# A change to a kernel

A Trainium2 kernel in Tile for eight cores. Each change is traced through the code before it is run; then its result is given, and at the end why.

## The reference

~~~python
import numpy as np
import jax
import jax.numpy as jnp
def _softmax(x, axis=-1):
    return jax.nn.softmax(x, axis=axis)
def _gelu(x):
    return jax.nn.gelu(x, approximate=True)
def _silu(x):
    return jax.nn.silu(x)
def _sigmoid(x):
    return jax.nn.sigmoid(x)
def _layernorm(x, axis=-1, eps=1e-05):
    m = jnp.mean(x, axis=axis, keepdims=True)
    v = jnp.var(x, axis=axis, keepdims=True)
    return (x - m) / jnp.sqrt(v + eps)
def _scatter_add(tgt, idx, src, axis=0):
    return tgt.at[idx].add(src)
def _segment_sum(src, seg, n):
    return jax.ops.segment_sum(src, seg, n)
kernel_name = 'mk_seq_postln_d1_jaxref_r8_ab09dc'
def setup_float32(seed: int=0):
    np.random.seed(seed)
    _w = jnp.asarray
    def _L0_attn_setup():
        import jax, jax.numpy as jnp
        import numpy as np
        EPS = 1e-06
        H = 16
        def rmsnorm(x, w):
            return x * jax.lax.rsqrt(jnp.mean(x * x, axis=-1, keepdims=True) + EPS) * w
        def l2norm(x):
            return x * jax.lax.rsqrt(jnp.sum(x * x, axis=-1, keepdims=True) + EPS)
        def delta_rule(q, k, v, beta):
            B, S, Hh, dk = q.shape
            dv = v.shape[-1]
            qt = jnp.moveaxis(q, 1, 0)
            kt = jnp.moveaxis(k, 1, 0)
            vt = jnp.moveaxis(v, 1, 0)
            bt = jnp.moveaxis(beta, 1, 0)
            def step(Sm, inp):
                qi, ki, vi, bi = inp
                Sk = jnp.einsum('bhkv,bhk->bhv', Sm, ki)
                upd = ki[..., :, None] * (vi - Sk)[..., None, :]
                Sm = Sm + bi[..., None, None] * upd
                oi = jnp.einsum('bhkv,bhk->bhv', Sm, qi)
                return (Sm, oi)
            S0 = jnp.zeros((B, Hh, dk, dv), q.dtype)
            _, out = jax.lax.scan(step, S0, (qt, kt, vt, bt))
            return jnp.moveaxis(out, 0, 1)
        key = jax.random.key(0)
        ks = jax.random.split(key, 12)
        B, S, D, F = (2, 256, 128, 512)
        std = 0.02
        inp = {'hidden_states': jax.random.normal(ks[0], (B, S, D), jnp.float32), 'Wq': jax.random.normal(ks[1], (D, D), jnp.float32) * std, 'Wk': jax.random.normal(ks[2], (D, D), jnp.float32) * std, 'Wv': jax.random.normal(ks[3], (D, D), jnp.float32) * std, 'Wb': jax.random.normal(ks[4], (D, H), jnp.float32) * std, 'Wo': jax.random.normal(ks[5], (D, D), jnp.float32) * std, 'ln1': jnp.ones((D,), jnp.float32), 'ln2': jnp.ones((D,), jnp.float32), 'Wg': jax.random.normal(ks[6], (D, F), jnp.float32) * std, 'Wu': jax.random.normal(ks[7], (D, F), jnp.float32) * std, 'Wd': jax.random.normal(ks[8], (F, D), jnp.float32) * std}
        return inp
    _L0_attn_in = _L0_attn_setup()
    def _L0_ffn_setup():
        import jax, jax.numpy as jnp
        import numpy as np
        FP8_MAX = 448.0
        key = jax.random.key(0)
        k_x, k_w, k_b = jax.random.split(key, 3)
        B, S, IN, OUT = (4, 1024, 128, 128)
        x = jax.random.normal(k_x, (B, S, IN), dtype=jnp.float32)
        w_fp32 = jax.random.normal(k_w, (OUT, IN), dtype=jnp.float32)
        weight_fp8 = w_fp32.astype(jnp.float8_e4m3fn).astype(jnp.float32)
        bias = jax.random.normal(k_b, (OUT,), dtype=jnp.float32)
        input_scale = jnp.ones((1,), dtype=jnp.float32)
        weight_scale = jnp.ones((1,), dtype=jnp.float32)
        return {'x': x, 'weight_fp8': weight_fp8, 'bias': bias, 'input_scale': input_scale, 'weight_scale': weight_scale}
    _L0_ffn_in = _L0_ffn_setup()
    _d = {'L0_attn_hidden_states': _L0_attn_in['hidden_states'], 'L0_attn_Wq': _L0_attn_in['Wq'], 'L0_attn_Wk': _L0_attn_in['Wk'], 'L0_attn_Wv': _L0_attn_in['Wv'], 'L0_attn_Wb': _L0_attn_in['Wb'], 'L0_attn_Wo': _L0_attn_in['Wo'], 'L0_attn_ln1': _L0_attn_in['ln1'], 'L0_attn_ln2': _L0_attn_in['ln2'], 'L0_attn_Wg': _L0_attn_in['Wg'], 'L0_attn_Wu': _L0_attn_in['Wu'], 'L0_attn_Wd': _L0_attn_in['Wd'], 'L0_ffn_weight_fp8': _L0_ffn_in['weight_fp8'], 'L0_ffn_bias': _L0_ffn_in['bias'], 'L0_ffn_input_scale': _L0_ffn_in['input_scale'], 'L0_ffn_weight_scale': _L0_ffn_in['weight_scale']}
    _x0 = _d['L0_attn_hidden_states']
    _d['L0_attn_hidden_states'] = jax.random.normal(jax.random.fold_in(jax.random.key(0), 1), (16, 512, 128), dtype=_x0.dtype)
    del _x0
    return _d
def reference_float32(L0_attn_hidden_states, L0_attn_Wq, L0_attn_Wk, L0_attn_Wv, L0_attn_Wb, L0_attn_Wo, L0_attn_ln1, L0_attn_ln2, L0_attn_Wg, L0_attn_Wu, L0_attn_Wd, L0_ffn_weight_fp8, L0_ffn_bias, L0_ffn_input_scale, L0_ffn_weight_scale):
    def _L0_attn_ref(hidden_states, Wq, Wk, Wv, Wb, Wo, ln1, ln2, Wg, Wu, Wd):
        import jax, jax.numpy as jnp
        import numpy as np
        EPS = 1e-06
        H = 16
        def rmsnorm(x, w):
            return x * jax.lax.rsqrt(jnp.mean(x * x, axis=-1, keepdims=True) + EPS) * w
        def l2norm(x):
            return x * jax.lax.rsqrt(jnp.sum(x * x, axis=-1, keepdims=True) + EPS)
        def delta_rule(q, k, v, beta):
            B, S, Hh, dk = q.shape
            dv = v.shape[-1]
            qt = jnp.moveaxis(q, 1, 0)
            kt = jnp.moveaxis(k, 1, 0)
            vt = jnp.moveaxis(v, 1, 0)
            bt = jnp.moveaxis(beta, 1, 0)
            def step(Sm, inp):
                qi, ki, vi, bi = inp
                Sk = jnp.einsum('bhkv,bhk->bhv', Sm, ki)
                upd = ki[..., :, None] * (vi - Sk)[..., None, :]
                Sm = Sm + bi[..., None, None] * upd
                oi = jnp.einsum('bhkv,bhk->bhv', Sm, qi)
                return (Sm, oi)
            S0 = jnp.zeros((B, Hh, dk, dv), q.dtype)
            _, out = jax.lax.scan(step, S0, (qt, kt, vt, bt))
            return jnp.moveaxis(out, 0, 1)
        B, S, D = hidden_states.shape
        dk = D // H
        x = rmsnorm(hidden_states, ln1)
        q = l2norm(jax.nn.silu(x @ Wq).reshape(B, S, H, dk))
        k = l2norm(jax.nn.silu(x @ Wk).reshape(B, S, H, dk))
        v = jax.nn.silu(x @ Wv).reshape(B, S, H, dk)
        beta = jax.nn.sigmoid(x @ Wb)
        o = delta_rule(q, k, v, beta).reshape(B, S, D)
        h = hidden_states + o @ Wo
        y = rmsnorm(h, ln2)
        h = h + jax.nn.silu(y @ Wg) * (y @ Wu) @ Wd
        return h
    def _L0_ffn_ref(x, weight_fp8, bias, input_scale, weight_scale):
        import jax, jax.numpy as jnp
        import numpy as np
        FP8_MAX = 448.0
        x_q = jnp.clip(x / input_scale, -FP8_MAX, FP8_MAX)
        x_dq = x_q.astype(jnp.float8_e4m3fn).astype(x.dtype) * input_scale
        w_dq = weight_fp8 * weight_scale
        out = jnp.einsum('bsi,oi->bso', x_dq, w_dq) + bias
        return out
    x = L0_attn_hidden_states
    x = _layernorm(x + _L0_attn_ref(x, L0_attn_Wq, L0_attn_Wk, L0_attn_Wv, L0_attn_Wb, L0_attn_Wo, L0_attn_ln1, L0_attn_ln2, L0_attn_Wg, L0_attn_Wu, L0_attn_Wd), axis=-1)
    x = _layernorm(x + _L0_ffn_ref(x, L0_ffn_weight_fp8, L0_ffn_bias, L0_ffn_input_scale, L0_ffn_weight_scale), axis=-1)
    return x
_drawn_inputs = setup_float32
def setup_float32(seed=0):
    import zlib
    import numpy as np
    out = dict(_drawn_inputs(seed))
    spreads = {'L0_attn_ln1': (1.0, 0.6), 'L0_attn_ln2': (1.0, 0.6)}
    factors = {'L0_attn_Wq': 3.12,
     'L0_attn_Wk': 3.108,
     'L0_attn_Wv': 3.086,
     'L0_attn_Wb': 8.0,
     'L0_attn_Wo': 3.096,
     'L0_attn_Wg': 3.544,
     'L0_attn_Wu': 3.528,
     'L0_attn_Wd': 3.534}
    for name, (base, spread) in spreads.items():
        noise = np.random.default_rng([zlib.crc32(name.encode()), seed]).standard_normal(out[name].shape)
        drawn = base * np.exp(spread * noise) if base else spread * noise
        out[name] = jnp.asarray(drawn.astype(out[name].dtype))
    for name, factor in factors.items():
        out[name] = (out[name] * factor).astype(out[name].dtype)
    return out
def setup_inputs():
    return {k: jnp.asarray(v).astype(jnp.bfloat16) for k, v in setup_float32(0).items()}
def reference(**inputs):
    out = reference_float32(**{k: v.astype(jnp.float32) for k, v in inputs.items()})
    return jax.tree.map(lambda v: v.astype(jnp.bfloat16), out)
~~~

## The kernel

This version passes the check below. Lines that stand in the diff are not repeated here, as marked.

~~~python
import ml_dtypes
import numpy as np
from concourse import mybir
import concourse.bass as bass
OP = mybir.AluOpType
AF = mybir.ActivationFunctionType
AX = mybir.AxisListType
PE, ACT, DVE, POOL = (getattr(mybir.EngineType, n) for n in ("PE", "Activation", "DVE", "Pool"))
BF = mybir.dt.bfloat16
FH = mybir.dt.float16
F32 = mybir.dt.float32
# ... lines 12 to 18 stand in the diff
PN = 120 * C
QN = 144 * C
def input_shard_spec():
    return {"L0_attn_hidden_states": (("core_a", "core_b", "hbm"), None, None)}
def _consts():
    p = np.arange(128)
    eye = np.eye(128, dtype=np.float32)
    blk = (p[:, None] // 8 == p[None, :] // 8).astype(np.float32)
    i4 = (p[:, None] % 32 == np.arange(32)[None, :]).astype(np.float32)
    sm = ((p[:, None] // 8) % 4 == np.arange(32)[None, :] // 8).astype(np.float32)
    pm = (p[:, None] // 32 == np.arange(128)[None, :] // 32).astype(np.float32)
    cm = (p[:, None] % 8 == np.arange(8)[None, :]).astype(np.float32)
    ck = np.repeat(cm, 128, axis=1)
    qm = (p[:, None] // 32 == np.arange(4)[None, :]).astype(np.float32)
    first = np.concatenate([eye, blk, i4, sm, pm, -eye], 1)
    return first.astype(ml_dtypes.bfloat16), ck.astype(ml_dtypes.bfloat16), np.concatenate([cm, qm], 1)
def kernel(tc, ins, outs):
    nc = tc.nc
    ve, sc, pe, gp, sy = nc.vector, nc.scalar, nc.tensor, nc.gpsimd, nc.sync
    i = {k.replace("L0_", ""): v for k, v in ins.items()}
    cmat, cmask, cvec = _consts()
    cmat_d, cmask_d, cvec_d = (nc.inline_tensor(a, name=n) for a, n in ((cmat, "cmat"), (cmask, "cmask"), (cvec, "cvec")))
    with tc.sbuf_pool(name="sb", bufs=1) as sb, tc.sbuf_pool(name="wk", bufs=2) as wk, \
            tc.psum_pool(name="mm", bufs=4) as pmm, tc.psum_pool(name="big", bufs=1) as pbig:
        def tl(name, shape, dt=FH, tag=None):
            return sb.tile(shape, dt, name=name, tag=tag or name)
        def mm(dt=F32):
            return pmm.tile([128, 512], dt, name="mm", tag="mm")
# ... lines 47 to 54 stand in the diff
        gp.dma_start(out=CB[:], in_=cmat_d[:, :])
        def load(name, shape, src, eng, dt=BF):
            t = tl(name, shape, dt)
            eng.dma_start(out=t[:], in_=src)
            return t
        wk_ = load("wk_", [128, 128], i["attn_Wk"][:, :], sy)
        ln1 = load("ln1", [128, 1], i["attn_ln1"][:].unsqueeze(1), gp)
        wq = load("wq", [128, 128], i["attn_Wq"][:, :], sy)
        wb = load("wb", [128, 16], i["attn_Wb"][:, :], gp)
        wv = load("wv", [128, 128], i["attn_Wv"][:, :], sy)
        CV = load("CV", [128, 12], cvec_d[:, :], sy, F32)
        CK = load("CK", [128, 1024], cmask_d[:, :], sy)
        ln2 = load("ln2", [128, 1], i["attn_ln2"][:].unsqueeze(1), sy)
        wo = load("wo", [128, 128], i["attn_Wo"][:, :], sy)
        wg = load("wg", [128, 512], i["attn_Wg"][:, :], sy)
        wu = load("wu", [128, 512], i["attn_Wu"][:, :], sy)
        wd = load("wd", [128, 4, 128], i["attn_Wd"].rearrange("(j p) d -> p j d", p=128), sy)
        w8 = load("w8", [128, 128], i["ffn_weight_fp8"][:, :], sy)
        bias = load("bias", [128, 128], i["ffn_bias"][:].unsqueeze(0).to_broadcast([128, 128]), sy)
        isc = load("isc", [128, 1], i["ffn_input_scale"][:].unsqueeze(0).to_broadcast([128, 1]), sy)
        wsc = load("wsc", [128, 1], i["ffn_weight_scale"][:].unsqueeze(0).to_broadcast([128, 1]), sy)
        def const(name, v, n=1):
            t = tl(name, [128, n], F32)
            ve.memset(t[:], v)
            return t
        eps6, half, warm = const("eps6", 1e-6), const("half", -0.5, 4), const("warm", 0.0)
        sc.activation(warm[:], eps6[:], AF.Sqrt)
        hot = tl("hot", [128, 512], BF)
        ve.memset(hot[:], 0.0)
        spin = mm()
        for _ in range(10):
            pe.matmul(spin[:], lhsT=hot[:, :128], rhs=hot[:], start=True, stop=True)
        l1f, l2f, isf, iinv, osc = (tl(n, [128, 1], F32) for n in ("l1f", "l2f", "isf", "iinv", "osc"))
        CH = tl("CH", [128, 576])
        ve.tensor_copy(CH[:], CB[:])
        CKH = tl("CKH", [128, 8, 128])
        idh, oneh, i4h, smh = CH[:, 0:128], CH[:, 128:256], CH[:, 256:288], CH[:, 288:320]
        padm, nidh = CH[:, 320:448].rearrange("p (g k) -> p g k", g=4), CH[:, 448:576]
        idb, oneb = CB[:, 0:128], CB[:, 128:256]
        ve.tensor_copy(l1f[:], ln1[:])
        wbx = tl("wbx", [128, 16, 8], BF)
        w8T = tl("w8T", [128, 128], BF)
        def late_params():
            gp.tensor_copy(CKH[:].rearrange("p c d -> p (c d)"), CK[:])
            ve.tensor_copy(l2f[:], ln2[:])
            ve.tensor_copy(isf[:], isc[:])
            ve.reciprocal(iinv[:], isf[:])
            ve.tensor_tensor(osc[:], isf[:], wsc[:], OP.mult)
            pw = mm(BF)
            pe.transpose(pw[:, 0:128], w8[:], idb)
            sc.copy(w8T[:], pw[:, 0:128])
        def rsqrt(out, v, eps, scale, n, name):
            u = tl(name, [128, n], F32)
# ... lines 108 to 324 stand in the diff
            sc.copy(U[:], ou[:, 0])
            yield
# ... lines 327 to 333 stand in the diff
                if k % 2:
# ... lines 335 to 341 stand in the diff
            for j in range(2):
                pe.matmul(ph[:, 128 * j:128 * j + 128], lhsT=oT[:, j], rhs=wo[:], start=(j == 0), stop=True, skip_group_check=True)
            h = j2(buf("h"))
            ve.tensor_tensor(h, j2(ph[:, :256]), xs, OP.add)
            ss, r2 = tl(f"ssh{b}{hh}", [128, 2], F32), tl(f"r2{b}{hh}", [128, 2], F32)
            for j in range(2):
                sqx = wk.tile([128, 128], BF, name="sqx")
                sc.activation(sqx[:], h[:, j, :], AF.Square, accum_out=ss[:, j:j + 1])
            yield
            rsqrt(r2[:], ss[:], 1e-6, 1.0 / 128, 2, f"r2u{b}{hh}")
            hx = j2(buf("hx"))
            gp.tensor_tensor(hx, h, xs, OP.add)
            yield
            y = j2(buf("y"))
            pt = mm(FH)
            for j in range(2):
                sc.activation(y[:, j, :], h[:, j, :], AF.Copy, scale=r2[:, j:j + 1])
                pe.transpose(pt[:, 128 * j:128 * j + 128], y[:, j, :], idh)
            yT = buf("yT")
            sc.activation(yT, pt[:, :256], AF.Copy, scale=l2f[:])
            yield
            a = buf("a").rearrange("p (f t) -> p f t", f=4)
            for f in range(4):
                pg = mm()
                pe.matmul(pg[:, :256], lhsT=wg[:, 128 * f:128 * f + 128], rhs=yT, start=True, stop=True)
                pe.matmul(pg[:, 256:], lhsT=wu[:, 128 * f:128 * f + 128], rhs=yT, start=False, stop=True, skip_group_check=True)
                sg = wk.tile([128, 256], F32, name="sg", tag=f"sg{b}")
                sc.activation(sg[:], pg[:, :256], AF.Silu)
                ve.tensor_tensor(a[:, f, :], pg[:, 256:], sg[:], OP.mult)
                yield
            pd = mm()
            for j in range(2):
                for f in range(4):
                    pe.matmul(pd[:, 128 * j:128 * j + 128], lhsT=a[:, f, 128 * j:128 * j + 128], rhs=wd[:, f, :],
                              start=(j == 0 and f == 0), stop=True, skip_group_check=True)
            z = j2(buf("z"))
            ve.tensor_tensor(z, j2(pd[:, :256]), hx, OP.add)
            yield
            def moments(z, name, inv=None):
                st, mv, rs, nm = (tl(f"{name}{q}{b}{hh}", [128, 2] + n, F32) for q, n in (("st", [6]), ("mv", [2]), ("rs", []), ("nm", [])))
                for j in range(2):
                    ve.bn_stats(st[:, j, :], z[:, j, :])
                for j in range(2):
                    ve.bn_aggr(mv[:, j, :], st[:, j, :])
                rsqrt(rs[:], mv[:, :, 1], 1e-5, 1.0, 2, f"{name}u{b}{hh}")
                if inv is not None:
                    ve.tensor_scalar(rs[:], rs[:], inv, None, OP.mult)
                ve.scalar_tensor_tensor(nm[:], mv[:, :, 0], -1.0, rs[:], OP.mult, OP.mult)
                return rs, nm
            rs, nm = moments(z, "l1", iinv[:])
            yield
            x1 = j2(buf("x1"))
            for j in range(2):
                sc.activation(x1[:, j, :], z[:, j, :], AF.Identity, scale=rs[:, j:j + 1], bias=nm[:, j:j + 1])
            xc, ex, xq = buf("xc"), buf("ex"), buf("xq")
            ve.tensor_scalar(xc, buf("x1"), 448.0, -448.0, OP.min, OP.max)
            ve.tensor_scalar(ex.bitcast(I32), xc.bitcast(I32), 0x7F800000, None, OP.bitwise_and)
            ve.tensor_scalar(ex, ex, 2.0 ** -6, 1.5 * 2.0 ** 20, OP.max, OP.mult)
            ve.tensor_tensor(xc, xc, ex, OP.add)
            ve.tensor_tensor(xq, xc, ex, OP.subtract)
            xb1 = j2(buf("xb1"))
            gp.tensor_scalar(xb1, x1, isf[:], 0.0, OP.mult, OP.add)
            gp.tensor_tensor(xb1, xb1, bias[:].unsqueeze(1).to_broadcast([128, 2, 128]), OP.add)
            yield
            pt = mm(FH)
            for j in range(2):
                pe.transpose(pt[:, 128 * j:128 * j + 128], xq[:, 128 * j:128 * j + 128], idh)
            xqT = buf("xqT")
            sc.copy(xqT, pt[:, :256])
            po = mm()
            for j in range(2):
                pe.matmul(po[:, 128 * j:128 * j + 128], lhsT=xqT[:, 128 * j:128 * j + 128], rhs=w8T[:],
                          start=(j == 0), stop=True, skip_group_check=True)
            z2 = j2(buf("z2"))
            ve.scalar_tensor_tensor(z2, j2(po[:, :256]), osc[:], xb1, OP.mult, OP.add)
            yield
            rs, nm = moments(z2, "l2")
            yield
            for j in range(2):
# ... lines 421 to 427 stand in the diff
                cc.wait_inc(recv, 16, acquire=[ev[:]])
            for b in range(NB):
                (sy if b else sc).dma_start(out=ov[hh, b], in_=ev[:, :, 256 * b:256 * b + 256])
        def run(gens):
            gens = list(gens)
            while gens:
# ... lines 434 to 500 stand in the diff
        gather(1)
~~~

## The check

Each version is built for the chip and then run in the instruction-level simulator with its race detector on. The run must end, and the outputs must be finite and agree with the reference within bounds. A version can fail by a data race, a semaphore race, a deadlock, NaN or inf, wrong values, a read of memory that it has not written, or a refusal by the build. The simulator fills memory that was never written with NaN and refuses most reads of bytes that still belong to an earlier tile. Tile gives a tile its slot at its first write; tiles of one tag take their slots in the order in which the code first writes them, while other ready work may be reordered; a deadlock over slots is found when the kernel is built.

## Change 1, to the kernel above

~~~diff
--- before.py
+++ after.py
@@ -12,7 +12,7 @@
 I32 = mybir.dt.int32
 NB = 2
 T = 16
-C = 64
+C = 32
 CB_ = 32
 POFF = [sum((15 - r) * C for r in range(s)) for s in range(16)]
 QOFF = [sum(2 * (16 - 2 * r) * C for r in range(s)) for s in range(9)]
@@ -47,8 +47,8 @@
         def bank(k, shape):
             return pbig.tile(shape, F32, name="big", tag=f"big{k}")
         x = tl("x", [128, 2, NB, 2, 128], BF)
-        xv = i["attn_hidden_states"].rearrange("b (h p j) d -> b p h (j d)", h=2, j=2)
-        xo = lambda b: x[:, :, b].rearrange("p h j d -> p h (j d)")
+        xv = i["attn_hidden_states"].rearrange("b (h p j) d -> h p b (j d)", h=2, j=2)
+        xo = lambda h: x[:, h].rearrange("p b j d -> p b (j d)")
         sy.dma_start(out=xo(0), in_=xv[0])
         sc.dma_start(out=xo(1), in_=xv[1])
         CB = tl("CB", [128, cmat.shape[1]], BF)
@@ -108,217 +108,231 @@
             ve.tensor_scalar(u[:], v, scale, eps, OP.mult, OP.add)
             gp.tensor_tensor(out, u[:], half[:, :n], OP.pow)
         fl = lambda a: a.rearrange("p t c -> p (t c)")
-        part = lambda a, b: a.rearrange("p t (h b c) -> p b t h c", h=2, b=NB)[:, b]
-        own = lambda a: a.rearrange("p (t h c) -> p t h c", t=T, h=2)
-        X, K = tl("X", [128, T, 3, C]), tl("K", [128, T, C])
-        vs, nb_ = tl("vs", [128, T, C], tag="s0"), tl("nb", [128, T, C], tag="s1")
-        nk, r2k, rq = tl("nk", [128, T, C], tag="s2"), tl("r2k", [128, T, C], F32, tag="s3"), tl("rq", [128, T, C])
-        V, c_ = tl("V", [128, T, C], tag="s4"), tl("c", [128, T, C], F32)
-        PK, GK = tl("PK", [128, PN], tag="PK"), tl("GK", [128, PN], tag="GK")
-        PQ, GQ = tl("PQ", [128, QN], tag="PQ"), tl("GQ", [128, QN])
-        for k in range(8):
-            o = QOFF[k] + (16 - 2 * k) * C
-            gp.memset(PQ[:, o:o + C], 0.0)
-        ss, r1 = tl("ss", [128, 4, NB], F32), tl("r1", [128, 4, NB], F32)
+        un = lambda a: a.rearrange("p (t c) -> p t c", t=T)
+        ss, r1 = tl("ss", [128, 2, 4], F32), tl("r1", [128, 2, 4], F32)
         last = {}
-        def squares(b):
+        def two(name, shape, dt=FH, tag=None):
+            return [tl(f"{name}{hh}", shape, dt, (tag or name) + str(hh)) for hh in range(2)]
+        X, K = two("X", [128, T, 3, C]), two("K", [128, T, C])
+        vs, nb_, nk, rq, V = (two(n, [128, T, C]) for n in ("vs", "nb", "nk", "rq", "V"))
+        r2k, c_ = (two(n, [128, T, C], F32) for n in ("r2k", "c"))
+        PK, GK, PQ, GQ = two("PK", [128, PN]), two("GK", [128, PN]), two("PQ", [128, QN]), two("GQ", [128, QN])
+        kt, km = two("kt", [128, 4, 128]), two("km", [128, 4, 8, 128])
+        wt, ut, um = two("wt", [128, 4, 128]), two("ut", [128, 4, 128]), two("um", [128, 4, 8, 128])
+        S4 = two("S4", [128, C, 32])
+        for hh in range(2):
+            for k in range(8):
+                o = QOFF[k] + (16 - 2 * k) * C
+                gp.memset(PQ[hh][:, o:o + C], 0.0)
+        def squares(hh):
             for j in range(4):
-                xj = x[:, j // 2, b, j % 2, :]
                 sqx = wk.tile([128, 128], BF, name="sqx")
-                sc.activation(sqx[:], xj, AF.Square, accum_out=ss[:, j, b:b + 1])
-            sc.activation(r1[:, :, b], ss[:, :, b], AF.Sqrt, bias=eps6[:], scale=1.0 / 128)
-            ve.reciprocal(r1[:, :, b], r1[:, :, b])
-        def front(b):
-            xh = tl(f"xh{b}", [128, 4, 128])
+                sc.activation(sqx[:], x[:, hh, j // 2, j % 2, :], AF.Square, accum_out=ss[:, hh, j:j + 1])
+            if hh:
+                rsqrt(r1[:, hh], ss[:, hh], 1e-6, 1.0 / 128, 4, "r1u")
+            else:
+                sc.activation(r1[:, hh], ss[:, hh], AF.Sqrt, bias=eps6[:], scale=1.0 / 128)
+                ve.reciprocal(r1[:, hh], r1[:, hh])
+        def front(hh):
+            xh = tl(f"xh{hh}", [128, 4, 128])
             pt = mm(FH)
-            xt = tl(f"xt{b}", [128, T, CB_])
-            for h in range(2):
-                for j in (2 * h, 2 * h + 1):
-                    ve.tensor_scalar(xh[:, j, :], x[:, h, b, j % 2, :], r1[:, j, b:b + 1], None, OP.mult)
+            xt = tl(f"xt{hh}", [128, T, C])
+            for b in range(NB):
+                for j in (2 * b, 2 * b + 1):
+                    ve.tensor_scalar(xh[:, j, :], x[:, hh, b, j % 2, :], r1[:, hh, j:j + 1], None, OP.mult)
                     pe.transpose(pt[:, 128 * j:128 * j + 128], xh[:, j, :], idh)
-                ve.tensor_scalar(xt[:, :, 16 * h:16 * h + 16].rearrange("p (q j) c -> p j c q", j=2),
-                                 pt[:, 256 * h:256 * h + 256].rearrange("p (j c q) -> p j c q", j=2, q=8),
+                ve.tensor_scalar(xt[:, :, 16 * b:16 * b + 16].rearrange("p (q j) c -> p j c q", j=2),
+                                 pt[:, 256 * b:256 * b + 256].rearrange("p (j c q) -> p j c q", j=2, q=8),
                                  l1f[:], None, OP.mult)
             yield
             def proj(w, o, f, sc_=1.0):
                 p = mm()
                 pe.matmul(p[:], lhsT=w, rhs=fl(xt[:]), start=True, stop=True)
-                sc.activation(o, own(p[:]), f, scale=sc_)
+                sc.activation(o, un(p[:]), f, scale=sc_)
             def norm(s_):
                 sq = wk.tile([128, 512], BF, name="sq", tag="sq")
-                ve.tensor_tensor(own(sq[:]), s_, s_, OP.mult)
+                ve.tensor_tensor(un(sq[:]), s_, s_, OP.mult)
                 p = mm()
                 pe.matmul(p[:], lhsT=oneb, rhs=sq[:], start=True, stop=True)
-                rt = wk.tile([128, 512], F32, name="rt", tag=f"rt{b}")
+                rt = wk.tile([128, 512], F32, name="rt", tag="rt")
                 sc.activation(rt[:], p[:], AF.Ln, bias=eps6[:])
                 return rt
-            proj(wk_[:], part(K[:], b), AF.Silu)
-            yield
-            proj(wq[:], part(X[:, :, 2, :], b), AF.Silu)
-            yield
-            proj(wv[:], part(vs[:], b), AF.Silu)
-            yield
-            th = tl(f"th{b}", [128, 512])
-            proj(wbx[:].rearrange("p h d -> p (h d)"), own(th[:]), AF.Tanh, 0.5)
-            last[b] = ve.tensor_scalar(part(nb_[:], b), own(th[:]), -0.5, -0.5, OP.mult, OP.add)
-            yield
-            rtk = norm(part(K[:], b))
-            yield
-            rtq = norm(part(X[:, :, 2, :], b))
-            yield
-            sc.activation(part(r2k[:], b), own(rtk[:]), AF.Exp, scale=-1.0)
-            yield
-            sc.activation(part(nk[:], b), own(rtk[:]), AF.Exp, scale=0.5)
-            yield
-            sc.activation(part(rq[:], b), own(rtq[:]), AF.Exp, scale=-0.5)
-            yield
-        def pk_row(r, eng):
+            proj(wk_[:], K[hh][:], AF.Silu)
+            yield
+            proj(wv[:], vs[hh][:], AF.Silu)
+            yield
+            th = tl(f"th{hh}", [128, 512])
+            proj(wbx[:].rearrange("p h d -> p (h d)"), un(th[:]), AF.Tanh, 0.5)
+            last[hh] = ve.tensor_scalar(nb_[hh][:], un(th[:]), -0.5, -0.5, OP.mult, OP.add)
+            yield
+            if hh:
+                for q in range(2):
+                    proj(wq[:], X[q][:, :, 2, :], AF.Silu)
+                    yield
+            rtk = norm(K[hh][:])
+            yield
+            if hh:
+                rtq = []
+                for q in range(2):
+                    rtq.append(norm(X[q][:, :, 2, :]))
+                    yield
+            sc.activation(r2k[hh][:], un(rtk[:]), AF.Exp, scale=-1.0)
+            yield
+            sc.activation(nk[hh][:], un(rtk[:]), AF.Exp, scale=0.5)
+            yield
+            if hh:
+                for q in range(2):
+                    sc.activation(rq[q][:], un(rtq[q][:]), AF.Exp, scale=-0.5)
+                    yield
+        def pk_row(hh, r, eng):
             m = 15 - r
-            eng.tensor_tensor(PK[:, POFF[r]:POFF[r] + m * C].rearrange("p (t c) -> p t c", c=C), K[:, r + 1:, :],
-                              K[:, r, :].unsqueeze(1).to_broadcast([128, m, C]), OP.mult)
+            eng.tensor_tensor(PK[hh][:, POFF[r]:POFF[r] + m * C].rearrange("p (t c) -> p t c", c=C), K[hh][:, r + 1:, :],
+                              K[hh][:, r, :].unsqueeze(1).to_broadcast([128, m, C]), OP.mult)
         def gram(P, G, k):
+            n = min(512, G.shape[1] - k)
             p = mm()
-            pe.matmul(p[:], lhsT=oneh, rhs=P[:, k:k + 512], start=True, stop=True)
-            sc.copy(G[:, k:k + 512], p[:])
-        def pq_row(r):
+            pe.matmul(p[:, :n], lhsT=oneh, rhs=P[:, k:k + n], start=True, stop=True)
+            sc.copy(G[:, k:k + n], p[:, :n])
+        def pq_row(hh, r):
             m = T - r
             o = QOFF[r // 2] + (r % 2) * (m + 2) * C
-            gp.tensor_tensor(PQ[:, o:o + m * C].rearrange("p (t c) -> p t c", c=C), X[:, r:, 2, :],
-                             K[:, r, :].unsqueeze(1).to_broadcast([128, m, C]), OP.mult)
-        def by_tokens(o, src, j0, n):
+            gp.tensor_tensor(PQ[hh][:, o:o + m * C].rearrange("p (t c) -> p t c", c=C), X[hh][:, r:, 2, :],
+                             K[hh][:, r, :].unsqueeze(1).to_broadcast([128, m, C]), OP.mult)
+        def by_tokens(o, src):
             kj = wk.tile([128, 4, T, 8], FH, name="kj")
-            ve.tensor_copy(kj[:, :n], src[:, :, 8 * j0:8 * (j0 + n)].rearrange("p t (j c) -> p j t c", c=8))
+            ve.tensor_copy(kj[:], src.rearrange("p t (j c) -> p j t c", c=8))
             pt = mm(FH)
-            for j in range(n):
+            for j in range(4):
                 pe.transpose(pt[:, 128 * j:128 * j + 128], kj[:, j].rearrange("p t c -> p (t c)"), idh)
-            sc.copy(o[:, j0:j0 + n].rearrange("p j d -> p (j d)"), pt[:, :128 * n])
-        kt, km = tl("kt", [128, 8, 128]), tl("km", [128, 8, 8, 128])
-        fill = [(c, 0) for c in range(8)]
-        def mask_kp(j):
-            gp.tensor_tensor(km[:, j], kt[:, j, :].unsqueeze(1).to_broadcast([128, 8, 128]), CKH[:], OP.mult)
-        def mask_k(c, h):
-            ve.tensor_scalar(km[:, 4 * h:4 * h + 4, c, :], kt[:, 4 * h:4 * h + 4], CV[:, c:c + 1], None, OP.mult)
-        acc = []
-        def init():
+            sc.copy(o[:].rearrange("p j d -> p (j d)"), pt[:, :512])
+        def mask_kp(hh, j):
+            gp.tensor_tensor(km[hh][:, j], kt[hh][:, j, :].unsqueeze(1).to_broadcast([128, 8, 128]), CKH[:], OP.mult)
+        def mask_k(hh, c):
+            ve.tensor_scalar(km[hh][:, :, c, :], kt[hh][:], CV[:, c:c + 1], None, OP.mult)
+        acc = {}
+        def init(hh):
             for k in range(2):
                 ts = slice(8 * k, 8 * k + 8)
-                ve.tensor_tensor(V[:, ts], vs[:, ts], nk[:, ts], OP.mult)
-                ve.tensor_tensor(c_[:, ts], nb_[:, ts], r2k[:, ts], OP.mult)
-            for q in range(4):
-                a = bank(q, [128, 4, 2, C])
-                acc.append(a)
-                tq = lambda t: t.rearrange("p (i q) c -> p q i c", q=4)[:, q]
-                pe.matmul(a[:, :, 0, :], lhsT=nidh, rhs=tq(V[:]), start=True, stop=True)
-                pe.matmul(a[:, :, 1, :], lhsT=idh, rhs=tq(K[:]), start=False, stop=True, skip_group_check=True)
-        def solve():
-            gk, gq = 2 * 512, 0
+                ve.tensor_tensor(V[hh][:, ts], vs[hh][:, ts], nk[hh][:, ts], OP.mult)
+                ve.tensor_tensor(c_[hh][:, ts], nb_[hh][:, ts], r2k[hh][:, ts], OP.mult)
+            for q in range(2):
+                a = bank(2 * hh + q, [128, 8, 2, C])
+                acc[hh, q] = a
+                tq = lambda t: t.rearrange("p (i q) c -> p q i c", q=2)[:, q]
+                pe.matmul(a[:, :, 0, :], lhsT=nidh, rhs=tq(V[hh][:]), start=True, stop=True)
+                pe.matmul(a[:, :, 1, :], lhsT=idh, rhs=tq(K[hh][:]), start=False, stop=True, skip_group_check=True)
+        def solve(hh):
+            Xh, G = X[hh], GK[hh]
             later = []
             for r in range(T):
                 n = 15 - r
-                ve.tensor_tensor(X[:, r, 0:2, :], acc[r % 4][:, r // 4],
-                                 c_[:, r, :].unsqueeze(1).to_broadcast([128, 2, C]), OP.mult)
+                ve.tensor_tensor(Xh[:, r, 0:2, :], acc[hh, r % 2][:, r // 2],
+                                 c_[hh][:, r, :].unsqueeze(1).to_broadcast([128, 2, C]), OP.mult)
                 for f in later:
                     f()
                 later = []
                 if r == T - 1:
                     break
-                g = GK[:, POFF[r]:POFF[r] + n * C].rearrange("p (t c) -> p t c", c=C)
-                tm = tl(f"tm{r}_", [128, n, 2, C], tag=f"tm{r % 2}_")
+                g = G[:, POFF[r]:POFF[r] + n * C].rearrange("p (t c) -> p t c", c=C)
+                tm = tl(f"tm{r}_{hh}", [128, n, 2, C], tag=f"tm{r % 2}_{hh}")
                 def prod(lo, hi):
                     ve.tensor_tensor(tm[:, lo:hi], g[:, lo:hi].unsqueeze(2).to_broadcast([128, hi - lo, 2, C]),
-                                     X[:, r, 0:2, :].unsqueeze(1).to_broadcast([128, hi - lo, 2, C]), OP.mult)
+                                     Xh[:, r, 0:2, :].unsqueeze(1).to_broadcast([128, hi - lo, 2, C]), OP.mult)
                 def add(t0, k, tm=tm, r=r):
-                    pe.matmul(acc[t0 % 4][:, t0 // 4:t0 // 4 + k], lhsT=idh,
-                              rhs=tm[:, t0 - r - 1:t0 - r + 4 * (k - 1)] if k == 1 else tm[:, bass.DynSlice(t0 - r - 1, k, step=4)],
+                    pe.matmul(acc[hh, t0 % 2][:, t0 // 2:t0 // 2 + k], lhsT=idh,
+                              rhs=tm[:, t0 - r - 1:t0 - r] if k == 1 else tm[:, bass.DynSlice(t0 - r - 1, k, step=2)],
                               start=False, stop=True, skip_group_check=True)
-                prod(0, 1)
-                add(r + 1, 1)
+                if n <= 2:
+                    prod(0, n)
+                    add(r + 1, 1)
+                else:
+                    prod(0, 1)
+                    add(r + 1, 1)
+                    prod(1, n)
                 if n > 1:
-                    prod(1, n)
-                    for t0 in (r + 2, r + 3, r + 4):
-                        if t0 < T:
-                            add(t0, (T - 1 - t0) // 4 + 1)
-                    if r + 5 < T:
-                        later.append(lambda t0=r + 5, add=add: add(t0, (T - 1 - t0) // 4 + 1))
-                for _ in range(2):
-                    if gk < PN:
-                        gram(PK, GK, gk)
-                        gk += 512
-                    elif gq < QN:
-                        gram(PQ, GQ, gq)
-                        gq += 512
-                if r >= 3 and fill:
-                    mask_k(*fill.pop(0))
-            while gq < QN:
-                gram(PQ, GQ, gq)
-                gq += 512
-        wt, ut, um = tl("wt", [128, 8, 128]), tl("ut", [128, 8, 128]), tl("um", [128, 8, 8, 128])
-        S4 = tl("S4", [128, C, 32])
-        ap, sf = tl("ap", [128, C, 4, 32], tag="PK"), tl("sf", [128, C, 4, 32], tag="GK")
-        sp = []
-        def mask_u(j, eng):
-            eng.tensor_tensor(um[:, j], ut[:, j, :].unsqueeze(1).to_broadcast([128, 8, 128]), CKH[:], OP.mult)
-        def block(j, split=False):
+                    add(r + 2, (T - 1 - r) // 2)
+                if n > 2:
+                    later.append(lambda t0=r + 3, add=add: add(t0, (T - 1 - t0) // 2 + 1))
+                yield
+        ap, sf = [], []
+        sp = {}
+        def mask_u(hh, j, eng):
+            eng.tensor_tensor(um[hh][:, j], ut[hh][:, j, :].unsqueeze(1).to_broadcast([128, 8, 128]), CKH[:], OP.mult)
+        def block(hh, j, split=False):
             p = mm()
             for g in range(4):
                 o, gs = p[32 * g:32 * g + 32, :256], slice(32 * g, 32 * g + 32)
-                pe.matmul(o, lhsT=wt[:, j, gs], rhs=km[:, j, :, gs], start=True, stop=True,
+                pe.matmul(o, lhsT=wt[hh][:, j, gs], rhs=km[hh][:, j, :, gs], start=True, stop=True,
                           tile_position=(0, 32 * g), skip_group_check=True)
                 pe.matmul(o, lhsT=CH[:, gs], rhs=i4h.unsqueeze(1).to_broadcast([128, 8, 32]), start=False, stop=True,
                           tile_position=(0, 32 * g), skip_group_check=True)
             for g in range(4):
                 gs = slice(32 * g, 32 * g + 32)
-                pe.matmul(sp[j // 2][gs, 8 * (j % 2):8 * (j % 2) + 8, :], lhsT=kt[:, j, gs], rhs=um[:, j, :, gs],
+                pe.matmul(sp[hh, j // 2][gs, 8 * (j % 2):8 * (j % 2) + 8, :], lhsT=kt[hh][:, j, gs], rhs=um[hh][:, j, :, gs],
                           start=(j % 2 == 0), stop=True, tile_position=(0, 32 * g), skip_group_check=True)
             for g in range(4):
-                o, i_ = ap[:, 8 * j:8 * j + 8, g, :], p[:, :256].rearrange("p (c k) -> p c k", k=32)
+                o, i_ = ap[hh][:, 8 * j:8 * j + 8, g, :], p[:, :256].rearrange("p (c k) -> p c k", k=32)
                 if split and g > 1:
                     ve.tensor_scalar(o, i_, CV[:, 8 + g:9 + g], None, OP.mult)
                 else:
                     sc.activation(o, i_, AF.Copy, scale=CV[:, 8 + g:9 + g])
-        at = lambda b, c: 32 * (c // 16) + 16 * b + c % 16
+        def trans(hh):
+            ap.append(tl(f"ap{hh}", [128, C, 4, 32], tag=f"PK{hh}"))
+            sf.append(tl(f"sf{hh}", [128, C, 4, 32], tag=f"GK{hh}"))
+            by_tokens(wt[hh], X[hh][:, :, 1, :])
+            by_tokens(ut[hh], X[hh][:, :, 0, :])
+            for b in range(NB):
+                sp[hh, b] = bank(2 * hh + b, [128, 16, 32])
+            for j in (0, 2):
+                mask_u(hh, j, ve)
+                block(hh, j, True)
+            for j in (1, 3):
+                mask_u(hh, j, ve)
         def pad(b, c, eng):
-            k = at(b, c)
-            eng.tensor_tensor(sf[:, k:k + 4], S4[:, k:k + 4, :].unsqueeze(2).to_broadcast([128, 4, 4, 32]),
+            hh, k = c // 16, 16 * b + c % 16
+            eng.tensor_tensor(sf[hh][:, k:k + 4], S4[hh][:, k:k + 4, :].unsqueeze(2).to_broadcast([128, 4, 4, 32]),
                               padm.unsqueeze(1).to_broadcast([128, 4, 4, 32]), OP.mult)
-        def chain(b):
-            for c in range(CB_ - 1):
-                k, k1, q = at(b, c), at(b, c + 1), sp[2 * (c // 16) + b]
+        def chain(b, hh):
+            q = sp[hh, b]
+            for c in range(16):
+                k = 16 * b + c
+                if hh and c == 15:
+                    break
+                S1 = S4[hh][:, k + 1, :] if c < 15 else S4[1][:, 16 * b, :]
                 with tc.high_priority():
-                    if c:
-                        pe.matmul(q[:, c % 16, :], lhsT=ap[:, k].rearrange("p g k -> p (g k)"), rhs=S4[:, k, :],
+                    if c or hh:
+                        pe.matmul(q[:, c, :], lhsT=ap[hh][:, k].rearrange("p g k -> p (g k)"), rhs=S4[hh][:, k, :],
                                   start=False, stop=True, skip_group_check=True)
-                    ve.tensor_tensor(S4[:, k1, :], q[:, c % 16, :], smh, OP.mult)
+                    ve.tensor_tensor(S1, q[:, c, :], smh, OP.mult)
                 if c % 4 == 3:
-                    pad(b, c - 3, ve)
+                    pad(b, 16 * hh + c - 3, ve)
                 yield
         ov = outs[0].rearrange("(r b) (h p j) d -> h b p r (j d)", b=NB, h=2, j=2)
         mine = [tl(f"mine{hh}", [128, NB, 256], BF) for hh in range(2)]
         F32S = ("h", "hx", "z", "x1", "xc", "ex", "xb1", "z2")
         FHS = ("oT", "y", "yT", "xq", "xqT", "a")
-        OLD = dict(h="s0", hx="s2", z="s4", x1="s1", a="s3")
         bufs = {}
         def tail_bufs(hh):
-            if hh:
-                w, v = tl("w32", [128, 4096], F32, "um"), tl("w16", [128, 8192], FH, "km")
+            w = [tl(f"w{q}{hh}", [128, 2048], F32, f"{q}m{hh}") for q in "ku"]
+            v = tl(f"w16{hh}", [128, 4608], FH, f"PQ{hh}" if hh else "w16")
             for n, k in enumerate(F32S):
-                bufs[k, hh] = w[:, 512 * n:512 * n + 512] if hh else tl(k, [128, 512], F32, OLD.get(k))[:]
+                bufs[k, hh] = w[n // 4][:, 512 * (n % 4):512 * (n % 4) + 512]
             for n, k in enumerate(FHS):
                 m = 2048 if k == "a" else 512
-                bufs[k, hh] = v[:, 512 * n:512 * n + m] if hh else tl(k, [128, m], FH, OLD.get(k))[:]
+                bufs[k, hh] = v[:, 512 * n:512 * n + m]
         def tail(b, hh):
-            k0 = 32 * hh + 16 * b
+            k0 = 16 * b
             cs = slice(k0, k0 + 16)
             buf = lambda k: bufs[k, hh].rearrange("p (b f) -> p b f", b=NB)[:, b]
             j2 = lambda a: a.rearrange("p (j d) -> p j d", j=2)
             if hh:
                 pad(b, 28, ve)
             ou = bank(2 * hh + b, [128, 2, T, 16])
-            pe.matmul(ou[:, 0], lhsT=idh, rhs=X[:, :, 0, cs], start=True, stop=True)
+            pe.matmul(ou[:, 0], lhsT=idh, rhs=X[hh][:, :, 0, cs], start=True, stop=True)
             for c in range(16):
                 k = k0 + c
-                pe.matmul(ou[:, :, :, c].rearrange("p k t -> p t k"), lhsT=sf[:, k].rearrange("p g k -> p (g k)"),
-                          rhs=X[:, :, 1:3, k], start=False, stop=True, skip_group_check=True)
+                pe.matmul(ou[:, :, :, c].rearrange("p k t -> p t k"), lhsT=sf[hh][:, k].rearrange("p g k -> p (g k)"),
+                          rhs=X[hh][:, :, 1:3, k], start=False, stop=True, skip_group_check=True)
                 if c % 8 == 7:
                     yield
             U = wk.tile([128, T, 16], FH, name="U", tag=f"U{b}")
@@ -327,7 +341,7 @@
             for k in range(8):
                 m = T - 2 * k
                 pr = wk.tile([128, 2, m, 16], FH, name="pr", tag=f"pr{b}")
-                g = GQ[:, QOFF[k]:QOFF[k + 1]].rearrange("p (e t c) -> p e t c", e=2, c=C)
+                g = GQ[hh][:, QOFF[k]:QOFF[k + 1]].rearrange("p (e t c) -> p e t c", e=2, c=C)
                 ve.tensor_tensor(pr[:], g[:, :, :, cs], U[:, 2 * k:2 * k + 2, :].unsqueeze(2).to_broadcast([128, 2, m, 16]), OP.mult)
                 for e in range(2):
                     pe.matmul(ou[:, 1, 2 * k + e:], lhsT=idh, rhs=pr[:, e, e:], start=False, stop=True, skip_group_check=True)
@@ -335,7 +349,7 @@
                     yield
             oT = j2(buf("oT"))
             tj = lambda a: a.rearrange("p (q j) c -> p j c q", j=2)
-            ve.tensor_tensor(oT.rearrange("p j (c q) -> p j c q", q=8), tj(ou[:, 1]), tj(rq[:, :, cs]), OP.mult)
+            ve.tensor_tensor(oT.rearrange("p j (c q) -> p j c q", q=8), tj(ou[:, 1]), tj(rq[hh][:, :, cs]), OP.mult)
             yield
             xs = x[:, hh, b]
             ph = mm()
@@ -421,7 +435,7 @@
                 sc.activation(mine[hh][:, b, 128 * j:128 * j + 128], z2[:, j, :], AF.Identity, scale=rs[:, j:j + 1], bias=nm[:, j:j + 1])
             yield
         def gather(hh):
-            ev = tl(f"ev{hh}", [128, 8, 512], BF, tag=("PQ", "GQ")[hh])
+            ev = tl(f"ev{hh}", [128, 8, 512], BF, tag=("PQ0", "GQ0")[hh])
             with tc.collective(replica_groups=[list(range(8))], shared_outs=[ev[:]], sems=1) as cc:
                 (recv,) = cc.sems
                 cc.remote_dma_broadcast_einops(ev[:], mine[hh][:].rearrange("p b f -> p (b f)"), remote_sem=recv, repeat="R p f -> S p R f")
@@ -434,67 +448,117 @@
                 for g in list(gens):
                     if next(g, gens) is gens:
                         gens.remove(g)
-        for b in range(NB):
-            squares(b)
+        def grams(hh, q=False):
+            P, G = (PQ[hh], GQ[hh]) if q else (PK[hh], GK[hh])
+            for k in range(0, G.shape[1], 512):
+                gram(P, G, k)
+                yield
+        def seq(*gens):
+            for g in gens:
+                yield from g
+        def calls(fs):
+            for f in fs:
+                f()
+                yield
+        def step(g):
+            return next(g, gens_end) is not gens_end
+        gens_end = object()
+        squares(0)
         gp.tensor_copy(wbx[:], wb[:].unsqueeze(2).to_broadcast([128, 16, 8]))
-        run(front(b) for b in range(NB))
+        f0 = front(0)
+        for _ in range(2):
+            next(f0)
         for r in range(10, 15):
-            pk_row(r, gp)
-        for r in range(T):
-            pq_row(r)
-        for r in (0, 1):
-            pk_row(r, ve)
-        for k in range(2):
-            gram(PK, GK, 512 * k)
-        by_tokens(kt, K, 0, 4)
-        by_tokens(kt, K, 4, 4)
-        for r in range(2, 10):
-            pk_row(r, ve)
-        init()
+            pk_row(0, r, gp)
         for _ in range(3):
-            mask_k(*fill.pop(0))
-        with tc.issue_after(last[1].ins):
+            next(f0)
+        for r in (0, 1, 2):
+            pk_row(0, r, ve)
+        g0 = grams(0)
+        next(g0)
+        run([f0])
+        next(g0)
+        init(0)
+        for r in range(3, 10):
+            pk_row(0, r, ve)
+        squares(1)
+        with tc.issue_after(last[0].ins):
             late_params()
-        for j in range(4, 8):
-            mask_kp(j)
-        solve()
-        chains = [chain(b) for b in range(NB)]
-        with tc.manual_schedule(engines={PE}):
-            ve.memset(S4[:, 0, :], 0.0)
-            ve.memset(S4[:, 16, :], 0.0)
-            by_tokens(ut, X[:, :, 0, :], 0, 4)
-            by_tokens(wt, X[:, :, 1, :], 0, 4)
-            mask_u(0, ve)
-            mask_u(2, ve)
-            by_tokens(ut, X[:, :, 0, :], 4, 4)
-            by_tokens(wt, X[:, :, 1, :], 4, 4)
-            for j in range(4, 8):
-                mask_u(j, gp)
-            sp += [bank(k, [128, 16, 32]) for k in range(4)]
-            block(0, True)
-            block(2, True)
-            mask_u(1, ve)
-            mask_u(3, ve)
-            for c in range(17):
-                for g in chains:
-                    next(g)
-                if c in (1, 3, 7, 9, 13, 14):
-                    block({1: 1, 3: 3, 7: 4, 9: 6, 13: 5, 14: 7}[c])
+        def half1():
+            f1 = front(1)
+            for k in range(3):
+                next(f1)
+                yield
+            for r in range(10, 15):
+                pk_row(1, r, gp)
+            for k in range(3):
+                next(f1)
+                yield
+            for r in range(16):
+                pq_row(0, r)
+            for r in range(0, 10, 2):
+                pk_row(1, r, ve)
+                pk_row(1, r + 1, ve)
+                step(f1)
+                yield
+            while step(f1):
+                yield
+            by_tokens(kt[1], K[1][:])
+            for j in range(4):
+                mask_kp(1, j)
+            for r in range(16):
+                pq_row(1, r)
+            init(1)
+            yield
+        h1 = half1()
+        s0 = solve(0)
+        fill = calls([lambda: by_tokens(kt[0], K[0][:])] + [lambda c=c: mask_k(0, c) for c in range(8)])
+        n = 0
+        while step(s0):
+            step(g0)
+            step(h1)
+            n += 1
+            if n > 3:
+                step(fill)
+        run([fill, h1])
+        for hh in range(2):
+            ve.memset(S4[0][:, 16 * hh, :], 0.0)
+        trans(0)
+        s1, g1 = solve(1), seq(grams(1), grams(0, True))
+        step(g1)
+        step(g1)
+        c0 = [chain(b, 0) for b in range(NB)]
+        n = 0
+        while step(s1):
+            step(g1)
+            step(g1)
+            for g in c0:
+                step(g)
+            if n in (1, 3):
+                block(0, {1: 1, 3: 3}[n])
+            n += 1
+        run(c0 + [g1])
+        trans(1)
         tail_bufs(0)
         back = [tail(b, 0) for b in range(NB)]
-        for c in range(17, CB_ - 1):
-            for g in chains:
-                next(g)
+        c1 = [chain(b, 1) for b in range(NB)]
+        g1 = grams(1, True)
+        for n in range(16):
+            for g in c1:
+                step(g)
+            if n in (1, 3):
+                block(1, {1: 1, 3: 3}[n])
             for g in back:
-                next(g)
+                step(g)
+            step(g1)
         tail_bufs(1)
         front2 = [tail(b, 1) for b in range(NB)]
         while front2 or back:
             for g in list(front2):
-                if next(g, back) is back:
+                if not step(g):
                     front2.remove(g)
             for g in list(back):
-                if next(g, front2) is front2:
+                if not step(g):
                     back.remove(g)
                     if not back:
                         gather(0)
~~~

### Trace

1. The hunks in order.
 - `C` goes from 64 to 32, so `PN` is 3840 and `QN` is 4608.
 - The `x` load is split by sequence half instead of by batch.
 - The per-column tiles become pairs indexed by `hh`, most of them made by `two`. `front`, `init`, `solve`, `block`, `chain` and the masks take `hh`.
 - Accumulators go from four banks of stride 4 to two banks per half with stride 2. `rt` now has one tag.
 - `tail_bufs` reuses `km*`, `um*` and `PQ1`, plus a new `w16`. `ap`/`sf` reuse `PK*`/`GK*`, and `ev` reuses `PQ0`/`GQ0`.
 - The driver becomes interleaved generators, and the manual schedule of the tensor engine goes.

2. The `x` load. `"h p b (j d)"` at index 0 gives [128, 2, 256], and `x[:, h]` gives the same shape. `squares` reads `x[:, hh, j // 2, j % 2, :]`, so `j // 2` is the batch, and `xs = x[:, hh, b]` in the tail matches. Both loads precede all readers.

3. Space, in bytes per partition.
 - Params and constants: about 15.2K. `X` 6144, `K` 2048, five fp16 pairs 10240, `r2k`/`c` 8192.
 - `PK`/`GK` tags, maximum 8192 each: 32768. `PQ`/`GQ`: 36864. `kt`/`km` 18432; `wt`/`ut`/`um` 20480; `S4` 4096.
 - `xh`/`xt`/`th` 6144; `tm` 7424; `w16` 9216; `mine` 2048. The two-slot pool: about 18.9K.
 - With the tail's small statistics tiles the total is near 200K against about 212,800, so about 12.7K is left. PSUM is four `mm` banks plus `big0`..`big3`, eight in all; [128, 8, 2, 32] fp32 is exactly 2048 bytes.

4. The solve. At r=0, n=15, `add(1, 1)` and `add(2, 7)` read tm rows 1,3..13; the deferred `add(3, 7)` reads 2,4..14. At r=7, n=8: `add(8,1)`, `add(9,4)` reads 1,3,5,7, and `add(10,3)` reads 2,4,6. At r=13, n=2: `prod(0, 2)`, `add(14,1)`, `add(15,1)`. At r=14, `add(15,1)`. Every target row gets each contribution once. The deferred one reaches row r+3 before it is read, being issued in trip r+1.

5. Does `GK` exist before a row reads it? Rows 0 and 1 end at column 928. Two chunks (1024 columns) are traced before row 0 and one more after each row; row 2 ends at 1344 with four chunks traced. Chunk 1 reads `PK` up to 1024, rows 1 and 2, and `pk_row(0, r, ve)` wrote 0, 1, 2 first. The last chunk has `n = 256`. For half 1 all `PK[1]` rows come from `half1`, which the `while step(s0)` loop steps to its end. `PQ` is nine whole chunks, with its holes cleared by `memset`.

6. The `rt` tag has two slots, yet `front(1)` makes `rtk`, `rtq[0]`, `rtq[1]` before any is read. Can that lock? The third tile's first write needs the slot of `rtk`, whose readers are the `Exp` calls for `r2k[1]` and `nk[1]`. Those depend only on `rtk` and need no tile of this tag and no `mm` bank, so they are ready work and may be placed ahead of the third `Ln`. No cycle forms.

7. PSUM bits in `block`. For j=0 the `start` matmuls of the four groups clear each quadrant of `sp[hh, 0]`; j=1 has start False on columns whose bits are clear, so it overwrites. The Trainium skill's page "PSUM — Partial Sum Buffer" says exactly this of a matmul without `first_mm`. `block(0, 1)` at n=1 precedes chain trip 8. The pairing (2,3) on `sp[hh, 1]` is the same.

8. The chain. At c=0 of half 0 only the mask product is written, and `S4[0][:, 0]` and `[:, 16]` are memset. At c=15, `S1` is `S4[1][:, 16 * b, :]`, read by half 1 at c=0. Half 1 breaks at c=15, and `pad(b, 28, ve)` in the tail covers columns 12..15.

9. Reused tags. `tail_bufs(0)` takes `km0`, `um0` after all `block(0, ...)` calls; 2048 fp32 is 8192 bytes, equal to `km`. `w16` ends at 512·5+2048 = 4608. `PQ1` is taken after `grams(1, True)`, nine steps in a loop of sixteen. `PQ0` and `GQ0` go to `ev` after their last readers in half 0's tail. Nothing overlaps out of order.

10. `front` order. `f0` gets two steps (xt, K), three more (vs, th with `last[0]`, norm), then `r2k`, `nk`; `init(0)` follows. In `f1`, steps 1 to 6 are xt, K, vs, th, and two q projections; then `pq_row(0, r)` reads `X[0][:, r:, 2, :]`. It has been written, but with what?

11. The writer is `for q in range(2): proj(wq[:], X[q][:, :, 2, :], AF.Silu)` under `if hh:`, run only with hh=1. `proj` issues `pe.matmul(p[:], lhsT=w, rhs=fl(xt[:]), ...)`. That `xt` is the closure's `tl(f"xt{hh}", ...)`, that is `xt1`. At q=0 the matmul therefore multiplies `wq` by the half-1 tokens and stores the result in `X[0]`. At q=1 it stores the same values in `X[1]`. Does any other line write q for half 0? `front(0)` has no q projection, and `solve` writes only `X[:, r, 0:2, :]`. None does.

12. Consequence: `X[0][..., 2, :]` holds q of tokens 256..511. It feeds `PQ[0]`, `GQ[0]`, `rq[0]` and the tail's `rhs=X[hh][:, :, 1:3, k]`, so the attention output of tokens 0..255 uses the wrong queries. The values are finite and of ordinary size. With `Wq`, `Wv`, `Wo` scaled by about 3, the attention term should be a tenth or more of the residual. The first layernorm and the ffn matmul carry it to half of all rows.

13. Weighing. Space, slots, banks, tile order and first reads all close on printed lines; the slot order of `rt` is the only place where a build-time deadlock had to be argued away. The query projection from the wrong half is certain on every schedule and nothing before it stops the run. The forecast is that the kernel builds, runs to the end, and returns finite outputs that disagree with the reference in the first sequence half.

Verdict before the run: it gives wrong values (chance of passing: 4 in 100).

### Result

The version gave wrong values.

~~~text
AssertionError: relative error 2.626900e-01 > 2e-2
assert 0.2626899715485713 < 0.02
~~~

## Trying a fix

Step 11 found the fault: for q=0, `proj(wq[:], X[q][:, :, 2, :], AF.Silu)` uses `xt1`. The wrong queries for tokens 0..255 explain relative error 2.626900e-01 against 2e-2. The repair must give each `q` its own tokens, keeping both projections in `front(1)`.

~~~diff
--- before.py
+++ after.py
@@ -134,8 +134,10 @@
                 sc.activation(r1[:, hh], ss[:, hh], AF.Sqrt, bias=eps6[:], scale=1.0 / 128)
                 ve.reciprocal(r1[:, hh], r1[:, hh])
+        xts = []
         def front(hh):
             xh = tl(f"xh{hh}", [128, 4, 128])
             pt = mm(FH)
             xt = tl(f"xt{hh}", [128, T, C])
+            xts.append(xt)
             for b in range(NB):
                 for j in (2 * b, 2 * b + 1):
@@ -146,7 +148,7 @@
                                  l1f[:], None, OP.mult)
             yield
-            def proj(w, o, f, sc_=1.0):
+            def proj(w, o, f, sc_=1.0, src=xt):
                 p = mm()
-                pe.matmul(p[:], lhsT=w, rhs=fl(xt[:]), start=True, stop=True)
+                pe.matmul(p[:], lhsT=w, rhs=fl(src[:]), start=True, stop=True)
                 sc.activation(o, un(p[:]), f, scale=sc_)
             def norm(s_):
@@ -168,5 +170,5 @@
             if hh:
                 for q in range(2):
-                    proj(wq[:], X[q][:, :, 2, :], AF.Silu)
+                    proj(wq[:], X[q][:, :, 2, :], AF.Silu, src=xts[q])
                     yield
             rtk = norm(K[hh][:])
~~~

`front(0)` starts before `front(1)`, so `xts[0]` holds the first half and `xts[1]` the second when both query projections are traced. `xt0` and `xt1` have separate tags, so keeping `xt0` longer adds no bytes and blocks no slot. Banks and tile order stay as they were in the run that ended. The remaining risk is a second, smaller numerical fault hidden under the wrong queries, which the traced chain, masks and column layouts make unlikely. Chance of passing: 91 in 100.

The patched version passed the check.

The pass confirms that feeding each `q` its own tokens cures the fault; the patched version was not run on a chip. Nothing else was hidden behind the wrong queries that the check can see. The patch gives up no part of the change and adds only the dependence of `X[0]`'s query projection on `xt0`, which the values need. No other printed projection has this slip.

## Why change 1 failed

The deciding rule comes from the code: a nested helper reads the tile that its enclosing call bound, whatever index the caller loops over. Before the change each `front(b)` projected its queries from its own `xt`, into its own part of `X`, so source and destination could not part. Every access of the failing version is ordered and legal, so a chip would compute the same wrong result (not run).

The trace in hindsight. The forecast was right, by the real cause. Step 11 decided it, finding no other writer of half 0's queries. Two details are loose, and neither touches the verdict. In step 4, `add(1, 1)` reads tm row 0, and only `add(2, 7)` reads rows 1,3..13. In step 9, the last readers of `PQ[0]` are the matmuls of `grams(0, True)`, all traced inside the `while step(s1)` loop (the chain `g1` has 17 chunks, and takes two steps before the loop and two a trip), before half 0's tail is traced; only `GQ[0]` has its last readers in that tail.

"a tenth or more of the residual" in step 12 was an estimate of one term and was not measured apart from the whole output. Step 6 rested on the scheduler placing the ready `Exp` calls ahead of the third `Ln`. That the version built and ran to a comparison settles that doubt, and the space sum of step 3 too. The patched version keeps both.

To carry over. When a generator that handled one half is changed to do work for both halves in a loop, check that every operand follows the loop index, inputs captured by a nested helper included, and not only the destination.
